# A change to a kernel

A Trainium2 kernel in raw Bass. Each change is traced through the code before it is run; then its result is given, and at the end why.

## The inputs

From the reference program:

~~~python
kernel_name = 'mk_gnn_resnorm_d1_gnn_r8_40db97'
~~~

The reference program's inputs, by name, type and shape:

~~~text
x: float32 [6250, 128]
src: int32 [100000]
dst: int32 [100000]
edge_type_8: int32 [100000]
node_type_8: int32 [6250]
L0_gnn_w_comp_k: float32 [8, 4]
L0_gnn_w_basis_k: float32 [4, 16384]
L0_gnn_w_comp_q: float32 [8, 4]
L0_gnn_w_basis_q: float32 [4, 16384]
L0_gnn_w_comp_v: float32 [8, 4]
L0_gnn_w_basis_v: float32 [4, 16384]
L0_gnn_w_comp_a: float32 [8, 4]
L0_gnn_w_basis_a: float32 [4, 16384]
L0_gnn_relation_pri: float32 [8, 8]
L0_gnn_relation_att: float32 [8, 8, 16, 16]
L0_gnn_relation_msg: float32 [8, 8, 16, 16]
L0_gnn_loop_weight: float32 [128, 128]
L0_gnn_bias: float32 [128]
~~~

## The kernel

This version passes the check below. Parts that the changes do not touch are left out, as marked.

~~~python
import concourse.bass as bass
from concourse import mybir
from contextlib import ExitStack
def graph_transformer_layer(
    nc: bass.Bass,
    x: bass.AP,
    src: bass.AP,
    dst: bass.AP,
    edge_type: bass.AP,
    node_type: bass.AP,
    comp_k: bass.AP,
    basis_k: bass.AP,
# ... lines 13 to 24 left out
):
    f32, i32, bf16 = mybir.dt.float32, mybir.dt.int32, mybir.dt.bfloat16
    ALU, ACT, AX = mybir.AluOpType, mybir.ActivationFunctionType, mybir.AxisListType
    P = 128
    N, D = x.shape
    E = src.shape[0]
    T, H, DK, _ = rel_att.shape
    NB = comp_k.shape[1]
# ... lines 33 to 35 left out
    BLOCKS = -(-N // P)
    NP = BLOCKS * P
    CB = 7
    CHUNKS = BLOCKS // CB
    CN = CB * P
    HALF = CN // 2
    assert CHUNKS * CB == BLOCKS and CN % 2 == 0 and HALF <= 512
    G = 32
    NBATCH = G // 4
    IL = 16
    IH = G // IL
    TROWS = 112
    TPR = 7
    TILES = TROWS * TPR
# ... lines 50 to 52 left out
    assert -(-E // P) <= TILES and TILES + BLOCKS - 1 <= P * TPR
    GROUPS = -(-(TILES + BLOCKS - 1) // G)
    IPR = 7
    ITEMS = P * IPR
    assert GROUPS * G <= ITEMS and GROUPS % 2 == 0
    W = D + H
# ... lines 59 to 62 left out
    WORK = 4 * P + 2 * 4 * P + 2 * 4 * D + WR * 4 * W + 2 * IH * P + 3 * IH * P
# ... lines 64 to 71 left out
    with ctx:
        def sb(name, shape, dt=f32):
            return ctx.enter_context(nc.sbuf_tensor(name, shape, dt))
        def pb(name):
            return ctx.enter_context(nc.psum_tensor(name, [P, 512], f32))
        def sem(name):
            return ctx.enter_context(nc.semaphore(name))
        ident = sb("ident", [P, P])
        ones = sb("ones", [1, P])
        lane = sb("lane", [P, P])
        item_no = sb("item_no", [P, IPR])
        type_no = sb("type_no", [96, 1])
        Ba = sb("Ba", [P, NB, D])
        Wl = sb("Wl", [P, D])
# ... lines 86 to 92 stand in the diff
        rows_idx = sb("rows_idx", [P, ITEMS], i32)
        iblk = sb("iblk", [1, ITEMS], i32)
        carries = sb("carries", [1, ITEMS])
        carry = sb("carry", [1, 3 * ITEMS], bf16)
        car = carry[:, :].rearrange("p (k i) -> p k i", k=3)
        kv = sb("kv", [P, 2 * G * 2 * D])
        onehot = sb("onehot", [P, 2 * G * P])
        work = sb("work", [P, WORK])
        seg = sb("seg", [P, 2 * (IH * P + 1)])
        rows8 = sb("rows8", [1, 3 * H * G])
        end_run = sb("end_run", [1, 2 * H * G + 2])
        end_out = sb("end_out", [1, 2 * H * G])
        run_top = sb("run_top", [1, 4 * H])
        cols = sb("cols", [P, 4])
        rise = sb("rise", [P, H])
        pair = sb("pair", [P, 2 * D])
        idx_now = [sb(f"idx_now{r}", [P, G], i32) for r in range(2)]
# ... lines 110 to 120 left out
        wv = s2.take(WR * 4 * W).rearrange("p (r u w) -> p r u w", r=WR, u=4)
# ... lines 122 to 125 left out
        s1 = Space(kv, 2 * G * 2 * D)
        x_in = [s1.take(CN) for _ in range(2)]
        xT = s1.take(CN)
# ... lines 129 to 131 left out
        w1 = Space(work, WORK)
        ntype = [w1.take(CN, 96).bitcast(i32) for _ in range(2)]
        is_type = [w1.take(CN // 2, 96).bitcast(bf16) for _ in range(2)]
        Bkv = w1.take(NB * 2 * D).rearrange("p (b k d) -> p b k d", b=NB, k=2)
        pri = w1.take(T)
        comp = w1.take(4 * NB, 96)
        comp_r = w1.take(4 * NB, 96)
        comp_p = w1.take(3 * 2 * NB, 96).bitcast(bf16).rearrange("p (k j) -> p k j", k=3)
        comp_s = w1.take(2 * NB, 96).bitcast(bf16)
        bias_in = w1.take(D, 96)
        bias_p = w1.take(3 * D // 2, 96).bitcast(bf16).rearrange("p (k d) -> p k d", k=3)
        h1 = Space(onehot, 2 * G * P)
        att = h1.take(T * RW)
        msg = h1.take(T * RW)
        coef_kv = h1.take(BLOCKS * 2 * NB)
# ... lines 147 to 173 left out
        x3 = [s3.take(CN) for _ in range(2)]
        base3 = [s3.take(CN) for _ in range(2)]
        y = [s3.take(CN) for _ in range(2)]
        yo = s3.take(CN)
# ... lines 178 to 180 left out
        stats = s3.take(CB * 6).rearrange("p (c k) -> p c k", c=CB)
        mv = s3.take(CB * 2).rearrange("p (c k) -> p c k", c=CB)
        rstd = s3.take(CB)
        shift = s3.take(CB)
        eps = s3.take(1)
        h3 = Space(onehot, 2 * G * P)
        anb = [h3.take(NB * CN).rearrange("p (b n) -> p b n", b=NB) for _ in range(2)]
        PB = [pb(f"pb{i}") for i in range(8)]
# ... lines 189 to 235 left out
        s_gathered = [[sem(f"s_gathered{r}_{b}") for b in range(NBATCH)] for r in range(2)]
# ... lines 237 to 240 left out
        s_edge_queries = sem("s_edge_queries")
# ... lines 242 to 253 left out
        s_weighted = sem("s_weighted")
        s_item_sums = sem("s_item_sums")
        s_pair_loaded = sem("s_pair_loaded")
        s_pair_turned = sem("s_pair_turned")
        s_pairT_copied = sem("s_pairT_copied")
        s_base_made = sem("s_base_made")
        s_base_copied = sem("s_base_copied")
# ... lines 261 to 266 stand in the diff
        s_products_copied = sem("s_products_copied")
        s_block_multiplied = sem("s_block_multiplied")
        s_residual = sem("s_residual")
        s_stats = sem("s_stats")
        s_mean_var = sem("s_mean_var")
        s_deviation = sem("s_deviation")
        s_inverse_deviation = sem("s_inverse_deviation")
        s_shift = sem("s_shift")
        s_normalised = sem("s_normalised")
        s_stored = sem("s_stored")
        block = ctx.enter_context(nc.Block())
        TERMS = 2 * NB
        XU = ((0, 4), (4, CB))
        def slot_uses(slot):
            return len(range(slot, BLOCKS, SLOTS))
        def copied(n):
            return n * RG + (RG if n < BLOCKS - 1 else 2)
# ... lines 284 to 287 left out
        TILES_AT, STARTS_AT, BIAS_AT, QUERIES_AT = 4, 8, 24, BLOCKS - 4
# ... lines 289 to 293 left out
        PAIRS = GROUPS - 1
        assert BLOCKS == 2 * PAIRS - 1
        BASE_BANK = 6
        TURN_PAIR_AT, BASE_PAIR_AT = 3, 6
        SUMS = [[12, 13], [14, 15]] + [[2 * k, 2 * k + 1] for k in range(6)]
        ADDS = [[11, 12], [13, 14, 15], [0]] + [[2 * k - 1, 2 * k] for k in range(1, 6)]
# ... lines 300 to 306 stand in the diff
        QBANK = [4, 5, 6, 7, 0, 1, 3]
        QGROUPS = [(0, 2), (2, 4), (4, CB)]
        mark = {}
        def weights_of(b):
# ... lines 311 to 316 stand in the diff
            if known(base) and base * per + k <= 0:
                return
            engine.wait_ge(s, base * per + k)
        def hold(engine):
            engine.wait_ge(s_const, 8)
        def hold_apart(engine):
            engine.sem_inc(s_hold, 1)
        @block.vector
        def _(dve):
# ... lines 326 to 343 left out
            did(v.tensor_tensor(comp_r, comp, comp_p[:, 0, :], ALU.subtract))
            did(v.tensor_copy(comp_p[:, 1, :], comp_r))
            did(v.tensor_tensor(comp_r, comp_r, comp_p[:, 1, :], ALU.subtract))
# ... lines 347 to 354 left out
            def terms(n):
# ... lines 356 to 358 left out
                for b in range(NB):
                    if b % 2 == 0:
                        dve.wait_ge(s_projected, n * 2 + b // 2 + 1)
                    for kind in range(2):
# ... lines 363 to 365 left out
                        if b == 0:
                            v.tensor_scalar(o, of, c, None, ALU.mult).then_inc(s_terms, 1)
                        else:
                            dve.wait_ge(s_terms, n * TERMS + 2 * (b - 1) + kind + 1)
                            v.scalar_tensor_tensor(o, of, c, o, ALU.mult, ALU.add).then_inc(s_terms, 1)
# ... lines 371 to 387 left out
            def starts():
                dve.wait_ge(s_tile_blocks_in, 16)
                tn = tfl[:, TILES:2 * TILES]
                v.tensor_tensor_scan(tcmp, tn, tn, 0.0, ALU.add, ALU.max).then_inc(s_scan, 1)
            def item_column(k):
                dve.wait_ge(s_pair_made, k + 1)
                v.tensor_reduce(fc[:, 0:2, k], pairs[k % 2].rearrange("p (a t) -> p a t", a=2), AX.X,
                                ALU.add).then_inc(s_column, 1)
# ... lines 396 to 412 left out
                    did(v.tensor_copy(bias3[32 * k:32 * k + 32, :], bias_p[32 * k:32 * k + 32, k, :]), "bias")
# ... lines 414 to 452 left out
            last = BLOCKS - 1
            for g in range(2, RG):
                dve.wait_ge(s_table_product, last * RG + g + 1)
                after(dve, s_table_stored[last % SLOTS], last // SLOTS, 16, 0)
                v.tensor_copy(stage_of(last, g), bank_of(g)).then_inc(s_table_split, 1)
            def combine(ch):
                for c0, c1 in QGROUPS:
                    for b in range(1, NB):
                        for c in range(c0, c1):
                            if b == 1:
                                dve.wait_ge(s_q_first, ch * CB + c + 1)
                            else:
                                dve.wait_ge(s_q_terms, (ch * CB + c0) * (NB - 1) + (b - 2) * (c1 - c0) + c - c0 + 1)
                            o = q_all[:, bass.ds((ch * CB + c) * D, D)]
                            v.scalar_tensor_tensor(o, PB[QBANK[c]][:, b * D:(b + 1) * D],
                                                   coef_q[:, bass.ds((ch * CB + c) * NB + b, 1)], o,
                                                   ALU.mult, ALU.add).then_inc(s_q_terms, 1)
# ... lines 470 to 475 left out
            def products(g, par, use, b):
                dve.wait_ge(s_gathered[par][b], use * 64 + 64)
                dve.wait_ge(s_edge_queries, g * NBATCH + b + 1)
# ... lines 479 to 481 left out
            def scores(g, par, b):
                dve.wait_ge(s_products, g * NBATCH + b + 1)
# ... lines 484 to 486 left out
                v.tensor_reduce(sc[:, :, l0:l0 + 4].rearrange("p h l -> p l h"),
                                prod[:, b % 2, :, :].rearrange("p u (h k) -> p u h k", h=H),
                                AX.X, ALU.add).then_inc(s_scores, 1)
# ... lines 490 to 497 left out
            def maxima(g, par, use):
# ... lines 499 to 515 left out
                def carried():
# ... lines 517 to 527 left out
                    step(v.tensor_tensor_scan(behind[:, ::-1], rows8[:, 3 * HG - 1:2 * HG - 1:-1],
                                              PB[7][0:1, 2 * HG - 1:HG - 1:-1], 0.0, ALU.add, ALU.max))
                    ready()
                    into = rows8[:, HG:2 * HG]
                    step(v.tensor_tensor(eout[:, 0, :, :, :], by_row(end_run[:, 0:HG]), by_row(into), ALU.add))
                    step(v.tensor_tensor(eout[:, 1, :, :, :], by_row(end_run[:, HG + 2:2 * HG + 2]),
                                         by_row(rows8[:, HG + 1:2 * HG + 1]), ALU.add))
                    ready()
                    step(v.tensor_tensor(eout[:, 0, 0, :, 0], run_in, r8[:, 1, :, 0], ALU.add))
                    step(v.memset(eout[:, 1, IH - 1, :, IL - 1:IL], -BIG))
                    assert k[0] == MX_CARRY
                def tops():
# ... lines 540 to 546 left out
                    step(v.tensor_tensor_scan(fwd, sg[:, 0:L], eT, 0.0, ALU.add, ALU.max))
                    ready()
                    step(v.tensor_tensor_scan(bwd[:, ::-1], sg[:, L:0:-1], fwd[:, ::-1], 0.0,
                                              ALU.add, ALU.max))
                    assert k[0] == MX_TOP
                def differences():
                    dve.wait_ge(s_tops_turned, g + 1)
                    step(v.tensor_tensor(diff, score[:, par, :], topT, ALU.subtract))
                    assert k[0] == MX_DIFF
                    step(v.tensor_tensor(delta, run_in, topT[0:1, 0:H * IL:IL], ALU.subtract))
                    ready()
                    v.tensor_copy(run_out, ahead[:, G - 1::G])
                    step(v.tensor_scalar(delta, delta, carries[0:1, bass.ds(g * G, 1)], None, ALU.mult))
                    assert k[0] == MX
                return scans, carried, tops, differences
            def weigh(g, par, b):
                dve.wait_ge(s_weights, g * NBATCH + wave_of[b][1] + 1)
                rows = rows_of(par, b)[:, :, D:2 * D]
                w = wv[:, b % WR, :, :]
                v.tensor_tensor(w[:, :, 0:D].rearrange("p u (h k) -> p u h k", h=H),
                                rows.rearrange("p u (h k) -> p u h k", h=H),
                                weights_of(b).unsqueeze(3).broadcast_to([P, 4, H, DK]), ALU.mult)\
                    .then_inc(s_weighted, 1)
            def blocks_of(g, i, count):
                return nc.values_load_multi_w_load_instructions(
                    iblk[0:1, bass.ds(g * G + i, count)], engines=(dve.engine,), min_val=0,
                    max_val=BLOCKS - 1, skip_runtime_bounds_check_because="clamped when written")[1]
            def rescale(g):
                (blk,) = blocks_of(g, 0, 1)
                a = agg[:, bass.ds(blk * W, W)]
                dve.wait_ge(s_rise, g + 1)
                after(dve, s_added, g, G, 0)
                v.tensor_tensor(a[:, 0:D].rearrange("p (h k) -> p h k", h=H),
                                a[:, 0:D].rearrange("p (h k) -> p h k", h=H),
                                rise[:, :].unsqueeze(2).broadcast_to([P, H, DK]), ALU.mult)\
# ... lines 582 to 588 stand in the diff
                blks = blocks_of(g, first, len(halves) * 2)
# ... lines 590 to 597 stand in the diff
            def merge(a, b):
                for k in range(max(len(a), len(b))):
                    for steps in (a, b):
                        if k < len(steps):
                            steps[k]()
            def group(g, par, use, prev):
                p, gp = 1 - par, g - 1
                scans, carried, tops, differences = maxima(gp, p, use if par else use - 1) if prev else [lambda: 0] * 4
                for s in range(NBATCH):
# ... lines 607 to 610 left out
                    elif s == 0:
                        late = adding(g - 2, ADDS[0]) if prev == 2 else [lambda: 0] * 4
# ... lines 613 to 620 left out
                    elif s == 1:
                        mine()
                        late = adding(g - 2, ADDS[1]) if prev == 2 else [lambda: 0] * 6
# ... lines 624 to 632 left out
                    else:
                        extra = [lambda b=b: weigh(gp, p, b) for b in WEIGHS[s]]
                        adds = adding(gp, ADDS[s])
                        if s == 2:
# ... lines 637 to 640 left out
                            merge(adds, [my_scores])
                        else:
                            merge(adds, [mine] + extra + [my_scores])
            dve.wait_ge(s_stage0, STAGE0)
            group(0, 0, 0, 0)
            group(1, 1, 0, 1)
            with dve.Fori(1, GROUPS // 2) as it:
                group(it * 2, 0, it, 2)
                group(it * 2 + 1, 1, it, 2)
# ... lines 650 to 665 stand in the diff
                ins.then_inc(s, 1)
# ... lines 667 to 672 stand in the diff
                chained(v.tensor_tensor(factor[par], rden.unsqueeze(1).broadcast_to([P, NB, CB, H]),
# ... lines 674 to 680 stand in the diff
                                             factor[par][:, b, c0:c1].unsqueeze(3).broadcast_to([P, c1 - c0, H, DK]),
                                             ALU.mult)
                    pr.then_inc(s_products_made, 1)
            def residual(ch, par):
                after(dve, s_normalised, ch - 1, CB, 0)
                for h, (c0, c1) in enumerate(((0, 4), (4, CB))):
                    dve.wait_ge(s_block_multiplied, ch * CB + c1)
                    v.scalar_tensor_tensor(y[par][:, c0 * D:c1 * D], PB[4 + 2 * par + h][:, 0:(c1 - c0) * D],
                                           0.0, x3[par][:, c0 * D:c1 * D], ALU.max, ALU.add)\
                        .then_inc(s_residual, 1)
                    dve.wait_ge(s_residual, ch * 2 + h + 1)
                    for c in range(c0, c1):
                        v.bn_stats(stats[:, c, :], y[par][:, c * D:(c + 1) * D]).then_inc(s_stats, 1)
                dve.wait_ge(s_stats, ch * CB + CB)
                after(dve, s_normalised, ch, CB, 0)
# ... lines 696 to 715 stand in the diff
            products3(0, 0)
            stage3(0, 0, first=True)
            stage3(1, 1)
# ... lines 719 to 726 stand in the diff
                after(sp, s_x_turned, ch - 1, 2, 0)
                rest = N - (CHUNKS - 1) * CN - (CB - 1) * P if ch == CHUNKS - 1 else P
                xi = x_in[ch % 2].rearrange("p (c d) -> p c d", c=CB)
                sp.dma_start(xi[:, 0:CB - 1, :],
                             x[ch * CN:ch * CN + (CB - 1) * P, :].rearrange("(c p) d -> p c d", p=P))\
                    .then_inc(s_x_loaded[ch % 2], 16)
                sp.dma_start(xi[0:rest, CB - 1, :], x[ch * CN + (CB - 1) * P:ch * CN + (CB - 1) * P + rest, :])\
                    .then_inc(s_x_loaded[ch % 2], 16)
            def types_chunk(ch):
# ... lines 736 to 738 left out
                many = N - (CHUNKS - 1) * CN if ch == CHUNKS - 1 else CN
                for k in range(3):
                    sp.dma_start(ntype[ch % 2][32 * k:32 * k + T, 0:many],
                                 node_type[ch * CN:ch * CN + many].rearrange("(a n) -> a n", a=1)
# ... lines 743 to 749 left out
            for kind, w in enumerate((basis_k, basis_v)):
# ... lines 751 to 759 left out
            def x_again(ch, par):
                after(sp, s_x_again_turned, ch - 1, CB, 0)
                hold(sp)
                rest = N - (CHUNKS - 1) * CN - (CB - 1) * P if known(ch) and ch == CHUNKS - 1 else P
                xi = x_q[par].rearrange("p (c d) -> p c d", c=CB)
                sp.dma_start(xi[:, 0:CB - 1, :],
                             x[bass.ds(ch * CN, (CB - 1) * P), :].rearrange("(c p) d -> p c d", p=P))\
                    .then_inc(s_x_again[par], 16)
                sp.dma_start(xi[0:rest, CB - 1, :], x[bass.ds(ch * CN + (CB - 1) * P, rest), :])\
                    .then_inc(s_x_again[par], 16)
            def indices(g, par):
                after(sp, s_scores, g - 2, NBATCH, NBATCH)
                hold(sp)
                sp.dma_start(idx_now[par][:, :], rows_idx[:, bass.ds(g * G, G)]).then_inc(s_indices[par], 16)
            def segments(g, par):
# ... lines 775 to 778 left out
                for i in range(IH):
                    sp.dma_start(seg3[:, i, :], item_bias[bass.ds(g * G + i * IL, IL), :]
                                 .rearrange("(a l) e -> a l e", a=1).broadcast_to([H, IL, P]))\
                        .then_inc(s_segments[par], 16)
            def load_pair(j):
# ... lines 784 to 789 left out
                else:
                    sp.dma_start(pair[0:N - j * 2 * P, 0:D], x[j * 2 * P:N, :]).then_inc(s_pair_loaded, 16)
# ... lines 792 to 806 left out
            for n in range(BLOCKS):
                ch = n // CB + 2
                if n % CB == 2 and ch < CHUNKS:
# ... lines 810 to 813 left out
                if n == BLOCKS - 1:
# ... lines 815 to 820 left out
            assert CHUNKS % 2 == 1
            with sp.Fori(1, CHUNKS // 2) as it:
                x_again(it * 2, 0)
                x_again(it * 2 + 1, 1)
            x_again(CHUNKS - 1, 0)
            load_pair(0)
            with sp.Fori(1, GROUPS // 2 - 1) as it:
# ... lines 828 to 835 left out
            for g in (GROUPS - 2, GROUPS - 1):
# ... lines 837 to 842 left out
            sp.wait_ge(s_weighted, (GROUPS - 1) * NBATCH)
            whole = BLOCKS - 1
            rest = N - whole * P
            def load(ch, par):
                after(sp, s_residual, ch - 1, 2, 0)
                hold(sp)
                last = known(ch) and ch == CHUNKS - 1
                n = CB - 1 if last else CB
                xc = x3[par].rearrange("p (c d) -> p c d", c=CB)
                sp.dma_start(xc[:, 0:n, :],
                             x[bass.ds(ch * CN, n * P), :].rearrange("(c p) d -> p c d", p=P))\
                    .then_inc(s_x3_loaded[par], 16)
                if last:
                    sp.dma_start(xc[0:rest, n, :], x[whole * P:N, :]).then_inc(s_x3_loaded[par], 16)
                sp.dma_start(base3[par].rearrange("p (c d) -> p c d", c=CB),
                             base_rows[bass.ds(ch * CN, CN), :].rearrange("(c p) d -> p c d", p=P))\
                    .then_inc(s_x3_loaded[par], 16)
# ... lines 860 to 872 stand in the diff
            with sp.Fori(0, CHUNKS // 2 - 1) as it:
                load(it * 2 + 2, 0)
                store(it * 2)
# ... lines 876 to 884 stand in the diff
            g_.memset(ident[:, :], 0.0).then_inc(s_const, 1)
            g_.memset(ones[:, :], 1.0).then_inc(s_const, 1)
            g_.iota(lane[:, :], [[1, P]], base=0, channel_multiplier=0,
                    allow_small_or_imprecise_dtypes=True).then_inc(s_const, 1)
            g_.iota(item_no[:, :], [[1, IPR]], base=0, channel_multiplier=IPR,
                    allow_small_or_imprecise_dtypes=True).then_inc(s_const, 1)
            for k in range(3):
                pool.wait_ge(s_const, 4 + k)
                g_.iota(type_no[32 * k:32 * k + 32, :], [[0, 1]], base=0, channel_multiplier=1,
                        allow_small_or_imprecise_dtypes=True).then_inc(s_const, 1)
            pool.wait_ge(s_const, 7)
            g_.affine_select(out=ident[:, :], in_=ident[:, :], compare_op=ALU.not_equal, fill=1.0,
# ... lines 897 to 920 left out
            for k in range(3):
                pool.dma_start(bias_in[32 * k:32 * k + 1, :], bias.rearrange("(a d) -> a d", a=1))\
# ... lines 923 to 931 left out
            did(g_.tensor_tensor(tstart, tcmp, tn, ALU.subtract))
            did(g_.tensor_tensor(tcmp, tb, tstart, ALU.subtract))
            did(g_.tensor_copy(tgap[:, 0:1], tcmp[:, 0:1]))
            did(g_.tensor_tensor(tgap[:, 1:TILES], tcmp[:, 1:TILES], tcmp[:, 0:TILES - 1], ALU.subtract))
# ... lines 936 to 958 left out
            did(g_.tensor_tensor(biasr[:, :, 1:P], lanes[:, :, 1:P], lanes[:, :, 0:P - 1], ALU.subtract))
            did(g_.memset(biasr[:, :, 0:1], 1.0))
            did(g_.tensor_scalar(biasr, biasr, 0.0, -BIG, ALU.is_gt, ALU.mult))
            pool.dma_start(item_bias.rearrange("(p c) e -> p c e", c=IPR), biasr).then_inc(s_item_starts, 16)
            for k in range(IPR):
                did(g_.tensor_scalar(lanes[:, k, :], lanes[:, k, :], -1.0, fc[:, 5, k:k + 1],
                                     ALU.mult, ALU.add))
            did(g_.tensor_copy(srcf, irows[:, :, 1, :]))
            did(g_.tensor_copy(etf, irows[:, :, 2, :]))
            did(g_.tensor_scalar(srcf, srcf, float(T), None, ALU.mult))
            g_.tensor_tensor(srcf, srcf, etf, ALU.add).then_inc(s_lanes_rows, 1)
# ... lines 970 to 972 left out
            last = ITEMS - 1
            it_, if_, il_ = krow[:, 0, :], krow[:, 1, :], krow[:, 2, :]
            did(g_.memset(carries[:, 0:1], 0.0))
            did(g_.tensor_tensor(carries[:, 1:], it_[:, 1:], it_[:, 0:last], ALU.subtract))
            did(g_.tensor_scalar(carries[:, 1:], carries[:, 1:], 1.0, None, ALU.is_equal))
            did(g_.tensor_tensor(it_[:, 1:], if_[:, 1:], il_[:, 0:last], ALU.subtract))
            did(g_.tensor_scalar(it_[:, 1:], it_[:, 1:], 0.0, None, ALU.is_equal))
            did(g_.tensor_tensor(carries[:, 1:], carries[:, 1:], it_[:, 1:], ALU.mult))
            did(g_.tensor_tensor(it_, if_, il_, ALU.subtract))
            did(g_.tensor_scalar(it_, it_, 0.0, None, ALU.is_equal))
            did(g_.tensor_tensor(if_, it_, carries[:, :], ALU.mult))
            did(g_.memset(il_[:, last:], 0.0))
            did(g_.tensor_tensor(il_[:, 0:last], it_[:, 0:last], carries[:, 1:], ALU.mult))
            for k, a in enumerate((if_, carries[:, :], il_)):
                did(g_.tensor_scalar(car[:, k, :], a, -1.0, BIG, ALU.add, ALU.mult))
            g_.memset(end_run[:, :], 0.0).then_inc(s_stage0, 1)
            g_.memset(run_top[:, :], 0.0).then_inc(s_stage0, 1)
            for r in range(2):
                g_.memset(seg[:, (r + 1) * (IH * P + 1) - 1:(r + 1) * (IH * P + 1)], -BIG)\
                    .then_inc(s_stage0, 1)
            pool.wait_ge(s_items_turned, 2 * IPR)
            g_.memset(agg[:, :], 0.0).then_inc(s_stage0, 1)
            for r in range(SLOTS):
                pool.wait_ge(s_table_stored[r], 16 * slot_uses(r))
            def gather(g, par, use):
                after(pool, s_indices[par], use, 16, 16)
                for b in range(NBATCH):
                    after(pool, s_weighted, g - 2, NBATCH, b + 1)
                    hold_apart(pool)
                    for u in range(4):
                        i = b * 4 + u
                        o = (par * G + i) * 2 * D
                        pool.indirect_dma_start(
                            out=kv[:, o:o + 2 * D], out_offset=None, in_=table,
                            in_offset=bass.IndirectOffsetOnAxis(ap=idx_now[par][:, i:i + 1], axis=0))\
                            .then_inc(s_gathered[par][b], 16)
            gather(0, 0, 0)
            gather(1, 1, 0)
# ... lines 1011 to 1016 stand in the diff
            act.wait_ge(s_setup, mark["comp_zero"])
            for k in range(3):
                for j, w in enumerate((comp_k, comp_v)):
                    act.dma_start(comp[32 * k:32 * k + T, j * NB:(j + 1) * NB], w).then_inc(s_comp_loaded, 16)
            act.wait_ge(s_setup, mark["rel_zero"])
            for h in range(H):
# ... lines 1023 to 1029 left out
            def copy_x(ch, u):
                c0, c1 = XU[u]
                act.wait_ge(s_x_turned, ch * 2 + u + 1)
                after(act, s_projected, (ch - 1) * CB + c1, 2, 0)
                a_.activation(xT[:, c0 * P:c1 * P], PB[0][:, 0:(c1 - c0) * P], ACT.Copy).then_inc(s_xT_copied, 1)
            def copy_coefs(ch):
                act.wait_ge(s_coef_product, ch + 1)
                each = (PB[7] if ch == 0 else PB[0])[:, 0:CB * 4 * NB].rearrange("p (c j) -> p c j", c=CB)
                for o, j0, j1 in ((coef_kv, 0, 2 * NB), (ca, 2 * NB, 3 * NB), (coef_q, 3 * NB, 4 * NB)):
                    w = (j1 - j0) * CB
                    cp = a_.activation(o[:, ch * w:(ch + 1) * w].rearrange("p (c j) -> p c j", c=CB),
                                       each[:, :, j0:j1], ACT.Copy)
                cp.then_inc(s_coef_copied, 1)
            def copy_kvT(n):
                act.wait_ge(s_kv_turned, n + 1)
                after(act, s_table_product, n - 1, RG, 0)
                a_.activation(kvT[:, n % 2, :, :].rearrange("p k n -> p (k n)"), PB[1][:, 0:2 * P], ACT.Copy)\
                    .then_inc(s_kvT_copied, 1)
            def copy_table(n, g):
                act.wait_ge(s_table_product, n * RG + g + 1)
                after(act, s_table_stored[n % SLOTS], n // SLOTS, 16, 0)
                a_.activation(stage_of(n, g), bank_of(g), ACT.Copy).then_inc(s_table_copied, 1)
            for n in range(BLOCKS + 2):
# ... lines 1053 to 1056 left out
                if 1 <= n <= BLOCKS:
                    copy_kvT(n - 1)
                if n < BLOCKS and at == 1:
                    copy_x(ch, 1)
                if ch + 1 < CHUNKS:
# ... lines 1062 to 1068 left out
            def copy_again(ch, u):
                c0, c1 = 4 * u, min(4 * u + 4, CB)
                act.wait_ge(s_x_again_turned, ch * CB + c1)
# ... lines 1072 to 1074 left out
            def query_first(ch, final=False):
                for c in range(CB):
                    act.wait_ge(s_q_product, ch * CB + c + 1)
                    hold(act)
                    a_.activation(q_all[:, bass.ds((ch * CB + c) * D, D)], PB[QBANK[c]][:, 0:D], ACT.Copy,
                                  scale=coef_q[:, bass.ds((ch * CB + c) * NB, 1)]).then_inc(s_q_first, 1)
                    if not final and c in (3, CB - 1):
                        copy_again(ch + 1, c // 4)
            def first_hot(b):
                after(act, s_one_hot, b, 1, 0)
                hold(act)
                for u in range(4):
                    square = a_.activation(sq[:, u, :], lane[:, :], ACT.Square,
                                           bias=neg_lane[:, bass.ds(b * 4 + u, 1)])
# ... lines 1089 to 1091 left out
                a_.activation(onehot[:, bass.ds(b * (4 * P), 4 * P)], sq[:, :, :].rearrange("p u e -> p (u e)"),
                              ACT.Relu, bias=1.0, scale=-1.0).then_inc(s_one_hot, 1)
            assert CHUNKS <= NBATCH
            act.wait_ge(s_table_product, BLOCKS * RG)
            act.wait_ge(s_items_copied, 2 * IPR)
            act.wait_ge(s_stage0, STAGE0)
            act.wait_ge(s_coef_copied, CHUNKS)
# ... lines 1099 to 1108 left out
            def one_hot(g, par, b):
                after(act, s_one_hot, g, NBATCH, b)
                hold(act)
                for u in range(4):
                    square = a_.activation(sq[:, u, :], lane[:, :], ACT.Square,
                                           bias=neg_lane[:, bass.ds(g * G + b * 4 + u, 1)])
                square.then_inc(s_squares, 1)
                act.wait_ge(s_squares, g * NBATCH + b + 1)
                after(act, s_item_sums, g - 2, 2 * NBATCH, 2 * b + 2)
                o = (par * G + b * 4) * P
                a_.activation(onehot[:, o:o + 4 * P], sq[:, :, :].rearrange("p u e -> p (u e)"), ACT.Relu,
                              bias=1.0, scale=-1.0).then_inc(s_one_hot, 1)
            def evacuate(g, b):
                act.wait_ge(s_one_hot_turned, g * NBATCH + b + 1)
# ... lines 1123 to 1132 left out
            def exponentials(g, b):
# ... lines 1134 to 1144 left out
                a_.activation(wv[:, b % WR, :, D:W], d, ACT.Exp).then_inc(s_weights, 1)
            def rise_exp(g):
                act.wait_ge(s_rise_placed, g + 1)
                after(act, s_rescaled, g, 2, 0)
                a_.activation(rise[:, :], PB[7][:, 8:8 + H], ACT.Exp).then_inc(s_rise, 1)
            def copy_pair(j):
                act.wait_ge(s_pair_turned, j + 1)
                w = pair_of(j) * P
                a_.activation(pair[:, 0:w], PB[BASE_BANK][:, 0:w], ACT.Copy).then_inc(s_pairT_copied, 1)
            def copy_base(j):
                act.wait_ge(s_base_made, j + 1)
                w = pair_of(j) * D
                a_.activation(pair[:, 0:w], PB[BASE_BANK][:, 0:w], ACT.Copy).then_inc(s_base_copied, 1)
            def group(g, par, prev, final=False):
                for s in range(NBATCH):
# ... lines 1160 to 1168 left out
                    if s + 2 < NBATCH:
                        evacuate(g, s + 2)
                    elif not final:
                        evacuate(g + 1, s + 2 - NBATCH)
                    if s + 3 < NBATCH:
                        if not (known(g) and g == 0):
                            one_hot(g, par, s + 3)
                    elif not final:
                        one_hot(g + 1, 1 - par, s + 3 - NBATCH)
# ... lines 1178 to 1181 left out
            act.wait_ge(s_q_terms, BLOCKS * (NB - 1))
# ... lines 1183 to 1186 left out
            with act.Fori(1, GROUPS // 2 - 1) as it:
                group(it * 2, 0, True)
                group(it * 2 + 1, 1, True)
            group(GROUPS - 2, 0, True)
            group(GROUPS - 1, 1, True, final=True)
            carry_terms(GROUPS - 1)
            exponentials(GROUPS - 1, 0)
            exponentials(GROUPS - 1, 1)
            rise_exp(GROUPS - 1)
            for b in range(2, NBATCH):
                exponentials(GROUPS - 1, b)
            def copy_products(ch, par, c):
                act.wait_ge(s_products_turned, ch * CB + c + 1)
                after(act, s_block_multiplied, ch, CB, c - 1)
                k = (par * CB + c) % 2
                a_.activation(anT[:, k, :, :].rearrange("p b n -> p (b n)"), PB[k][:, :], ACT.Copy)\
                    .then_inc(s_products_copied, 1)
# ... lines 1204 to 1209 stand in the diff
                    if c == 3 and not first:
                        deviation(ch - 1)
                if not final:
                    copy_products(ch + 1, 1 - par, 0)
            copy_products(0, 0, 0)
            stage3(0, 0, first=True)
            stage3(1, 1)
            with act.Fori(1, CHUNKS // 2) as it:
# ... lines 1218 to 1229 stand in the diff
            def turn_x(ch, u):
                if u == 0:
                    pe.wait_ge(s_x_loaded[ch % 2], ch // 2 * 32 + 32)
                bank_free()
                c0, c1 = XU[u]
                for c in range(c0, c1):
                    mm = t_.transpose(PB[0][:, (c - c0) * P:(c - c0 + 1) * P], x_in[ch % 2][:, c * D:(c + 1) * D],
# ... lines 1237 to 1277 left out
            def table_rows(n):
                pe.wait_ge(s_kvT_copied, n + 1)
                for kind, rel in enumerate((att, msg)):
# ... lines 1281 to 1331 left out
            pe.wait_ge(s_coef_copied, CHUNKS)
            pe.wait_ge(s_table_copied, copied(BLOCKS - 1))
# ... lines 1334 to 1344 left out
            pe.wait_ge(s_q_terms, BLOCKS * (NB - 1))
# ... lines 1346 to 1348 left out
            def turn(g, par, b):
                pe.wait_ge(s_one_hot, g * NBATCH + b + 1)
# ... lines 1351 to 1355 left out
            def queries(g, b):
                blks = nc.values_load_multi_w_load_instructions(
                    iblk[0:1, bass.ds(g * G + b * 4, 4)], engines=(pe.engine,), min_val=0,
                    max_val=BLOCKS - 1, skip_runtime_bounds_check_because="clamped when written")[1]
                pe.wait_ge(s_spread_copied, g * NBATCH + b + 1)
# ... lines 1361 to 1364 left out
                mm.then_inc(s_edge_queries, 1)
            def turn_scores(g, par):
                pe.wait_ge(s_scores, g * NBATCH + NBATCH)
# ... lines 1368 to 1398 left out
            def sums(g, par, k, banks=SBANKS):
                b, h = k // 2, k % 2
                pe.wait_ge(s_weighted, g * NBATCH + b + 1)
# ... lines 1402 to 1420 left out
            def group(g, par, prev, final=False):
                gp, p = g - 1, 1 - par
                for s in range(NBATCH):
# ... lines 1424 to 1437 left out
                    if s < 2:
                        halves = SUMS[s] if prev == 2 else []
                        whose = (g - 2, par)
                    else:
                        halves = SUMS[s] if prev else []
                        whose = (gp, p)
                    for k in halves[0:1]:
                        sums(*whose, k)
                    if s + 1 < NBATCH:
                        queries(g, s + 1)
                    elif not final:
# ... lines 1449 to 1453 left out
                    for k in halves[1:]:
# ... lines 1455 to 1459 left out
            pe.wait_ge(s_setup, mark["bias"])
            group(0, 0, 0)
            group(1, 1, 1)
            with pe.Fori(1, GROUPS // 2 - 1) as it:
                group(it * 2, 0, 2)
                group(it * 2 + 1, 1, 2)
            group(GROUPS - 2, 0, 2)
            group(GROUPS - 1, 1, 2, final=True)
            g = GROUPS - 1
# ... lines 1469 to 1477 left out
            pe.wait_ge(s_products, GROUPS * NBATCH)
            for k in range(2 * NBATCH):
                sums(g, 1, k, LAST_SBANKS)
            def turn_products(ch, par, c):
                if c == 0:
                    pe.wait_ge(s_products_made, 1 if known(ch) and ch == 0 else ch + 2)
                if known(ch) and ch == 0 and c == FIRST_PART:
# ... lines 1485 to 1490 left out
            def stage3(ch, par, use, final=False):
                for c in range(CB):
                    if c + 1 < CB:
                        turn_products(ch, par, c + 1)
                    elif not final:
                        turn_products(ch + 1, 1 - par, 0)
                    if c % 4 == 0:
# ... lines 1498 to 1504 stand in the diff
                        mm = t_.matmul(o, anT[:, (par * CB + c) % 2, b, :], Ba[:, b, :],
                                       start=False, stop=(b == NB - 1))
                    mm.then_inc(s_block_multiplied, 1)
            turn_products(0, 0, 0)
            stage3(0, 0, 0)
            stage3(1, 1, 0)
            with pe.Fori(1, CHUNKS // 2) as it:
                stage3(it * 2, 0, it)
                stage3(it * 2 + 1, 1, it)
            stage3(CHUNKS - 1, 0, CHUNKS // 2, final=True)
# ... lines 1515 to 1535 left out
~~~

## The check

Each version is built for the chip and then run in the instruction-level simulator with its race detector on. The run must end, and the outputs must be finite and agree with the reference within bounds. A version can fail by a data race, a semaphore race, a deadlock, NaN or inf, wrong values, a read of memory that it has not written, or a refusal by the build. The simulator fills memory that was never written with NaN and refuses most reads of bytes that still belong to an earlier tile.

## Change 1, to the kernel above

~~~diff
--- before.py
+++ after.py
@@ -86,7 +86,9 @@
         bias_ones = sb("bias_ones", [96, D // 2 + P // 2])
         bias3 = bias_ones[:, 0:D // 2].bitcast(bf16)
         ones3 = bias_ones[:, D // 2:D // 2 + P // 2].bitcast(bf16)
-        q_all = sb("q_all", [P, BLOCKS * D])
+        q_store = sb("q_store", [P, BLOCKS * W])
+        q_all = q_store[:, 0:BLOCKS * D]
+        agg2 = q_store[:, :]
         agg = sb("agg", [P, BLOCKS * W])
         ca = sb("ca", [P, BLOCKS * NB])
         neg_lane = sb("neg_lane", [P, ITEMS])
@@ -261,6 +263,8 @@
         s_base_stored = sem("s_base_stored")
         s_added = sem("s_added")
         s_x3_loaded = [sem(f"s_x3_loaded{r}") for r in range(2)]
+        s_second_zeroed = sem("s_second_zeroed")
+        s_merged = sem("s_merged")
         s_factors = sem("s_factors")
         s_products_made = sem("s_products_made")
         s_products_turned = sem("s_products_turned")
@@ -300,7 +304,7 @@
         SBANKS = [4, 5]
         LAST_SBANKS = [4, 5, 0, 2, 3]
         FIRST_PART = 3
-        SPLIT = 4
+        LAST_PARTS = ((0, 4), (4, 6), (6, CB))
         WEIGHS = [[], [], [0, 1], [2], [3], [4], [5, 6], [7]]
         wave_of = {b: (w[0], w[-1]) for w in WEIGHS for b in w}
         STAGE0 = 5
@@ -311,6 +315,10 @@
             return PB[1][:, b % 2 * 4 * H:(b % 2 + 1) * 4 * H].rearrange("p (u h) -> p u h", u=4)
         def pair_of(j):
             return 1 if known(j) and j == PAIRS - 1 else 2
+        def last_out(c, n):
+            if c == CB - 1:
+                return PB[6][:, 0:D]
+            return PB[4 + c // 4][:, c % 4 * D:(c % 4 + n) * D]
         def known(g):
             return isinstance(g, int)
         def after(engine, s, base, per, k):
@@ -582,7 +590,7 @@
                     .then_inc(s_rescaled, 1)
                 v.tensor_tensor(a[:, D:W], a[:, D:W], rise[:, :], ALU.mult).then_inc(s_rescaled, 1)
                 dve.wait_ge(s_rescaled, g * 2 + 2)
-            def adding(g, halves, banks=SBANKS):
+            def adding(g, halves, banks=SBANKS, sides=(agg,)):
                 if not halves:
                     return []
                 first = halves[0] * 2
@@ -590,8 +598,11 @@
                 def add(i):
                     if i % 2 == 0:
                         dve.wait_ge(s_item_sums, g * 2 * NBATCH + i // 2 + 1)
-                    after(dve, s_added, g, G, i)
-                    a = agg[:, bass.ds(blks[i - first] * W, W)]
+                    if i > 0 and len(sides) == 2:
+                        after(dve, s_added, g, G, i - 1)
+                    else:
+                        after(dve, s_added, g, G, i)
+                    a = sides[i % len(sides)][:, bass.ds(blks[i - first] * W, W)]
                     v.tensor_tensor(a, a, PB[banks[i // 2 % len(banks)]][:, (i % 2) * 256:(i % 2) * 256 + W],
                                     ALU.add).then_inc(s_added, 1)
                 return [lambda i=i: add(i) for i in range(first, first + len(halves) * 2)]
@@ -650,16 +661,18 @@
             g = GROUPS - 1
             late = adding(g - 1, ADDS[0] + ADDS[1])
             for k, steps in enumerate(maxima(g, 1, GROUPS // 2 - 1)):
+                steps()
                 late[2 * k]()
                 late[2 * k + 1]()
-                steps()
             late[8]()
             late[9]()
             weigh(g, 1, 0)
             rescale(g)
             weigh(g, 1, 1)
+            dve.wait_ge(s_second_zeroed, 1)
             for b in range(NBATCH):
-                merge(adding(g, range(2 * b, 2 * b + 2), LAST_SBANKS), [lambda: weigh(g, 1, b + 2)] if b + 2 < NBATCH else [])
+                merge(adding(g, range(2 * b, 2 * b + 2), LAST_SBANKS, (agg, agg2)),
+                      [lambda: weigh(g, 1, b + 2)] if b + 2 < NBATCH else [])
             dve.wait_ge(s_added, GROUPS * G)
             v.memset(eps, EPS)
             def chained(ins, s, base, k):
@@ -667,6 +680,18 @@
                 dve.wait_ge(s, base + k)
             def products3(ch, par):
                 ag = agg[:, bass.ds(ch * (CB * W), CB * W)].rearrange("p (c w) -> p c w", c=CB)
+                ag2 = agg2[:, bass.ds(ch * (CB * W), CB * W)].rearrange("p (c w) -> p c w", c=CB)
+                def join(k, c0, c1, w0, w1):
+                    v.tensor_tensor(ag[:, c0:c1, w0:w1], ag[:, c0:c1, w0:w1], ag2[:, c0:c1, w0:w1], ALU.add)\
+                        .then_inc(s_merged, 1)
+                begun = known(ch) and ch == 0
+                if begun:
+                    join(0, 0, CB, D, W)
+                    join(1, 0, FIRST_PART, 0, D)
+                    dve.wait_ge(s_merged, 1)
+                else:
+                    join(0, 0, CB, 0, W)
+                    dve.wait_ge(s_merged, ch + 3)
                 chained(v.tensor_scalar(rden, ag[:, :, D:W], 1e-30, None, ALU.max), s_factors, ch * V3, 1)
                 chained(v.reciprocal(rden, rden), s_factors, ch * V3, 2)
                 cab = ca[:, bass.ds(ch * (CB * NB), CB * NB)].rearrange("p (c b) -> p b c", b=NB)
@@ -674,7 +699,12 @@
                                         cab.unsqueeze(3).broadcast_to([P, NB, CB, H]), ALU.mult),
                         s_factors, ch * V3, V3)
                 after(dve, s_products_turned, ch - 1, CB, 0)
-                for c0, c1 in ((0, FIRST_PART), (FIRST_PART, CB)) if known(ch) and ch == 0 else ((0, CB),):
+                if begun:
+                    dve.wait_ge(s_merged, 2)
+                for c0, c1 in ((0, FIRST_PART), (FIRST_PART, CB)) if begun else ((0, CB),):
+                    if begun and c0 > 0:
+                        join(2, c0, c1, 0, D)
+                        dve.wait_ge(s_merged, 3)
                     for b in range(NB):
                         pr = v.tensor_tensor(anb[par][:, b, c0 * D:c1 * D].rearrange("p (c h k) -> p c h k", c=c1 - c0, h=H),
                                              ag[:, c0:c1, 0:D].rearrange("p c (h k) -> p c h k", h=H),
@@ -696,20 +726,42 @@
                 hold_apart(dve)
                 for c in range(CB):
                     v.bn_aggr(mv[:, c, :], stats[:, c, :]).then_inc(s_mean_var, 1)
-            def normalise(ch, par, cs=range(CB)):
+            def normalise(ch, par):
                 dve.wait_ge(s_deviation, ch + 1)
                 v.reciprocal(rstd, rstd).then_inc(s_inverse_deviation, 1)
                 dve.wait_ge(s_inverse_deviation, ch + 1)
-                if len(cs) < CB:
-                    v.scalar_tensor_tensor(shift, mv[:, :, 0], -1.0, rstd, ALU.mult, ALU.mult).then_inc(s_shift, 1)
                 after(dve, s_stored, ch, 16, 0)
-                for c in cs:
+                for c in range(CB):
                     v.tensor_scalar(yo[:, c * D:(c + 1) * D], y[par][:, c * D:(c + 1) * D],
                                     mv[:, c, 0:1], rstd[:, c:c + 1], ALU.subtract, ALU.mult)\
                         .then_inc(s_normalised, 1)
-            def stage3(ch, par, first=False, final=False):
-                if not final:
-                    products3(ch + 1, 1 - par)
+            def finish(ch, par):
+                yl = y[par]
+                for h, (c0, c1) in enumerate(LAST_PARTS):
+                    dve.wait_ge(s_block_multiplied, ch * CB + c1)
+                    o = last_out(c0, c1 - c0)
+                    v.scalar_tensor_tensor(yl[:, c0 * D:c1 * D], o, 0.0, x3[par][:, c0 * D:c1 * D],
+                                           ALU.max, ALU.add).then_inc(s_residual, 1)
+                    dve.wait_ge(s_residual, ch * 2 + h + 1)
+                    for c in range(c0, c1):
+                        v.bn_stats(stats[:, c, :], yl[:, c * D:(c + 1) * D]).then_inc(s_stats, 1)
+                    dve.wait_ge(s_stats, ch * CB + c1)
+                    for c in range(c0, c1):
+                        v.bn_aggr(mv[:, c, :], stats[:, c, :]).then_inc(s_mean_var, 1)
+                    dve.wait_ge(s_deviation, ch + h + 1)
+                    v.reciprocal(rstd[:, c0:c1], rstd[:, c0:c1]).then_inc(s_inverse_deviation, 1)
+                    dve.wait_ge(s_inverse_deviation, ch + h + 1)
+                    if h == 1:
+                        v.scalar_tensor_tensor(shift[:, c0:c1], mv[:, c0:c1, 0], -1.0, rstd[:, c0:c1],
+                                               ALU.mult, ALU.mult).then_inc(s_shift, 1)
+                        continue
+                    dve.wait_ge(s_stored, ch * 16)
+                    for c in range(c0, c1):
+                        v.tensor_scalar(yo[:, c * D:(c + 1) * D], yl[:, c * D:(c + 1) * D],
+                                        mv[:, c, 0:1], rstd[:, c:c + 1], ALU.subtract, ALU.mult)\
+                            .then_inc(s_normalised, 1)
+            def stage3(ch, par, first=False):
+                products3(ch + 1, 1 - par)
                 if not first:
                     normalise(ch - 1, 1 - par)
                 residual(ch, par)
@@ -719,8 +771,9 @@
             with dve.Fori(1, CHUNKS // 2) as it:
                 stage3(it * 2, 0)
                 stage3(it * 2 + 1, 1)
-            stage3(CHUNKS - 1, 0, final=True)
-            normalise(CHUNKS - 1, 0, range(SPLIT))
+            normalise(CHUNKS - 2, 1)
+            dve.wait_ge(s_normalised, (CHUNKS - 1) * CB)
+            finish(CHUNKS - 1, 0)
         @block.sync
         def _(sp):
             def x_chunk(ch):
@@ -860,13 +913,9 @@
             def store(ch):
                 sp.wait_ge(s_normalised, ch * CB + CB)
                 hold(sp)
-                last = known(ch) and ch == CHUNKS - 1
-                n = CB - 1 if last else CB
                 oc = yo.rearrange("p (c d) -> p c d", c=CB)
-                sp.dma_start(out[bass.ds(ch * CN, n * P), :].rearrange("(c p) d -> p c d", p=P),
-                             oc[:, 0:n, :]).then_inc(s_stored, 16)
-                if last:
-                    sp.dma_start(out[whole * P:N, :], oc[0:rest, n, :]).then_inc(s_stored, 16)
+                sp.dma_start(out[bass.ds(ch * CN, CN), :].rearrange("(c p) d -> p c d", p=P),
+                             oc[:, :, :]).then_inc(s_stored, 16)
             assert CHUNKS % 2 == 1
             load(0, 0)
             load(1, 1)
@@ -876,9 +925,18 @@
                 load(it * 2 + 3, 1)
                 store(it * 2 + 1)
             load(CHUNKS - 1, 0)
-            for ch in range(CHUNKS - 3, CHUNKS):
+            for ch in range(CHUNKS - 3, CHUNKS - 1):
                 store(ch)
-            sp.wait_ge(s_stored, 16 * (CHUNKS + 1))
+            ch, c1 = CHUNKS - 1, LAST_PARTS[0][1]
+            oc = yo.rearrange("p (c d) -> p c d", c=CB)
+            sp.wait_ge(s_normalised, ch * CB + c1)
+            sp.dma_start(out[ch * CN:ch * CN + c1 * P, :].rearrange("(c p) d -> p c d", p=P),
+                         oc[:, 0:c1, :]).then_inc(s_stored, 16)
+            sp.wait_ge(s_normalised, ch * CB + CB)
+            sp.dma_start(out[ch * CN + c1 * P:whole * P, :].rearrange("(c p) d -> p c d", p=P),
+                         oc[:, c1:CB - 1, :]).then_inc(s_stored, 16)
+            sp.dma_start(out[whole * P:N, :], oc[0:rest, CB - 1, :]).then_inc(s_stored, 16)
+            sp.wait_ge(s_stored, 16 * (CHUNKS + 2))
         @block.gpsimd
         def _(pool):
             g_ = nc.gpsimd
@@ -1011,6 +1069,8 @@
             with pool.Fori(1, GROUPS // 2) as it:
                 gather(it * 2, 0, it)
                 gather(it * 2 + 1, 1, it)
+            pool.wait_ge(s_edge_queries, GROUPS * NBATCH)
+            g_.memset(agg2, 0.0).then_inc(s_second_zeroed, 1)
         @block.scalar
         def _(act):
             a_ = nc.scalar
@@ -1204,6 +1264,17 @@
             def deviation(ch):
                 act.wait_ge(s_mean_var, ch * CB + CB)
                 a_.activation(rstd, mv[:, :, 1], ACT.Sqrt, bias=eps[:, 0:1]).then_inc(s_deviation, 1)
+            def finish(ch, par):
+                for h, (c0, c1) in enumerate(LAST_PARTS):
+                    act.wait_ge(s_mean_var, ch * CB + c1)
+                    a_.activation(rstd[:, c0:c1], mv[:, c0:c1, 1], ACT.Sqrt, bias=eps[:, 0:1])\
+                        .then_inc(s_deviation, 1)
+                    if h == 1:
+                        act.wait_ge(s_shift, 1)
+                        act.wait_ge(s_stored, ch * 16)
+                        for c in range(c0, c1):
+                            a_.activation(yo[:, c * D:(c + 1) * D], y[par][:, c * D:(c + 1) * D], ACT.Identity,
+                                          bias=shift[:, c:c + 1], scale=rstd[:, c:c + 1]).then_inc(s_normalised, 1)
             def stage3(ch, par, first=False, final=False):
                 for c in range(1, CB):
                     copy_products(ch, par, c)
@@ -1218,12 +1289,7 @@
                 stage3(it * 2, 0)
                 stage3(it * 2 + 1, 1)
             stage3(CHUNKS - 1, 0, final=True)
-            deviation(CHUNKS - 1)
-            act.wait_ge(s_shift, 1)
-            act.wait_ge(s_stored, (CHUNKS - 1) * 16)
-            for c in range(SPLIT, CB):
-                a_.activation(yo[:, c * D:(c + 1) * D], y[0][:, c * D:(c + 1) * D], ACT.Identity,
-                              bias=shift[:, c:c + 1], scale=rstd[:, c:c + 1]).then_inc(s_normalised, 1)
+            finish(CHUNKS - 1, 0)
         @block.tensor
         def _(pe):
             t_ = nc.tensor
@@ -1498,7 +1564,10 @@
                         after(pe, s_residual, ch - 1, 2, 0)
                     if c == 0:
                         pe.wait_ge(s_x3_loaded[par], (use + 1) * 32 + (16 if known(ch) and ch == CHUNKS - 1 else 0))
-                    o = PB[4 + 2 * par + c // 4][:, c % 4 * D:(c % 4 + 1) * D]
+                    last = known(ch) and ch == CHUNKS - 1
+                    o = last_out(c, 1) if last else PB[4 + 2 * par + c // 4][:, c % 4 * D:(c % 4 + 1) * D]
+                    if last and c == CB - 1:
+                        pe.wait_ge(s_residual, (ch - 1) * 2 + 1)
                     t_.matmul(o, ident[:, :], base3[par][:, c * D:(c + 1) * D], start=True, stop=False)
                     pe.wait_ge(s_products_copied, ch * CB + c + 1)
                     for b in range(NB):
~~~

### Trace

1. Hunks, in order:
   - `q_all` becomes a view of `q_store` [P, BLOCKS*W]; `agg2` is the whole of it.
   - `s_second_zeroed` and `s_merged` are new. `LAST_PARTS` replaces `SPLIT`.
   - `last_out` maps last-chunk outputs to PB4, PB5 and PB6.
   - `adding` gains `sides` and a looser `s_added` wait.
   - The tail of DVE runs `steps()` before the late adds, waits for the zeroing, and alternates agg and agg2.
   - `products3` joins agg2 into agg.
   - `normalise` loses `cs`; DVE `finish` handles the last chunk in three parts.
   - SP stores the last chunk with three DMAs. Pool zeroes agg2. ACT gets `finish`. PE uses `last_out` and waits on `s_residual`.

2. Sizes. `BLOCKS == 2 * PAIRS - 1`, seven blocks per chunk and the GROUPS formula fit GROUPS = 26, BLOCKS = 49, CHUNKS = 7. The layouts give D = 128, NB = 4 and, from `H*IL`, H = 8, so W = 136. The growth is 49*8*4 = 1568 B per partition. Is there room?
   - Setup and constants (ident, ones, lane, item_no, type_no, Ba, Wl, bias_ones): 4640.
   - q_store and agg: 53312. ca: 784. neg_lane, rows_idx, iblk, carries: 14336. carry: 5376.
   - kv: 65536. onehot: 32768. seg through idx_now: 10688.
   - These come to 187440.
   - work is 15360 + 2176*WR, and WR is left out. A ring of 4 divides the 8 batches and gives 24064, for 211504 against about 208 KiB by the Trainium skill's SBUF page. That fits by about 1,200 B, but WR and any further allocation are unseen.

3. Zeroing agg2. Could the memset hit q_all while it is being read? Pool waits `s_edge_queries` >= 208. Each `mm.then_inc(s_edge_queries, 1)` closes a batch, and the Trainium skill's tensor engine page says matmuls complete in program order. The q_all writers precede PE through `s_q_terms`. Pool reaches the memset after its last gather, which needs weights of group 23. DVE waits `s_second_zeroed` >= 1 after the scores of group 25 were traced, so no cycle appears. All 6664 words are written before any add.

4. Alternating adds. Item i uses side i%2.
   - i=0 waits 800. i=1 waits 800 too, but writes agg2.
   - i=2 waits 801, so item 0 is done. i=31 waits 830, so items 0..29 are done.
   
   The last add on the same side is i-2, so a repeated block is covered. Rescale touches agg only, agg2 starts at zero, and a sum of two partials is linear. PE's banks are still freed by in-order `s_added`.

5. The reorder in the tail. `late` holds items 22..31 of group 24, for sums 11..15. Previously late[0..1] preceded `scans`; now they follow it, late[2..3] follow `carried`, and so on. Could PE hold back something `carried` or `tops` needs behind a sum that waits for those adds? With two banks, sum 13 waits for add 11 and sum 14 for add 12. One cycle would be sum 14 placed before the transfer that `carried` awaits. PE's lines 1469 to 1477 are left out, so this stays open; nothing printed makes the cycle. On data, `carried`, `tops` and `differences` touch score rows while the adds touch agg and PB4/PB5, so swapping them leaves values alone.

6. `products3`.
   - Chunk 0: join 0 covers columns D:W, join 1 blocks 0..2. The wait for 1 precedes the denominator and the wait for 2 the first products. Join 2 on blocks 3..6 has its wait for 3 before the second part.
   - Chunk 1: one join brings 4, waited as ch+3 = 4. Chunk 6: 9 and 9.
   
   `dve.wait_ge(s_added, GROUPS * G)` precedes every join. Join 2 writes blocks 3..6 while products of 0..2 may run: disjoint. Both inputs start at partition 0, so no quadrant trouble.

7. PSUM of the last chunk, ch=6, par=0. Blocks 0..3 go to PB4, 4 and 5 to PB5 columns 0:256, 6 to PB6 columns 0:128. Chunk 5 (par 1) used PB6 for blocks 0..3. Is PB6 free? PE waits `s_residual` >= 5*2+1 = 11, the count of chunk 5's first half, whose instruction read PB6. The second half reads PB7, another bank. While DVE reads PB5 for part 1 (`s_block_multiplied` >= 48), PE writes PB6. PB4 and PB5 were freed at 10. No collision.

8. DVE `finish` buffers. The removed `residual(6)` carried waits on `s_normalised`; the new line waits for 42, all of chunk 5. That frees y[0], mv and rstd. stats was read by chunk 5's bn_aggr, complete before ACT's deviation(5), on which `normalise(5)` waited. Counts: residual 13, 14, 15; stats 46, 48, 49; mean_var the same on ACT; deviation 7, 8, 9 after deviation(5) made 6; inverse 7, 8, 9. All match. rstd and mv slices of different parts are disjoint.

9. Is `s_normalised` >= 46 ambiguous, since both DVE and ACT increment it? ACT's blocks 4 and 5 need `s_shift`, issued on DVE after the four part-0 instructions. The Trainium skill calls VectorE's queue strict FIFO, though DRAIN is no data fence. The increments are attached to the instructions themselves, and the deviation and inverse waits sit between. DVE's sixth block comes after too, so part 0 supplies 43..46.

10. `s_stored`. Six earlier stores make 96. DVE waits 96 before part 0, and the part-0 store follows from that. ACT's wait for 96 runs after `s_shift`, hence after DVE saw 96; the part-0 store's increments cannot stand in for store 5. The yo slices 4:6 and 6 are disjoint from the DMA in flight. The last wait is 16*9 = 144 = 6+3 stores. Rows: 5376..5888, then 5888..6144 (two blocks), then the rest.

11. Liveness of the end. ACT's deviation(5) stands after copy_products(6,3); PE reaches that without needing `normalise(5)`, since block 6's wait for 11 comes from `residual(5)`. `products3(6)` runs in stage3(5). No cycle. `hold_apart` now increments `s_hold` once less; no printed line waits on it.

12. Weighing: no printed line fails. The riskiest new access is PE's write of PB6 for block 48, closed by `pe.wait_ge(s_residual, (ch - 1) * 2 + 1)`. The residual doubts are the unseen PE tail in step 5 (a deadlock) and the tight space in step 2. The forecast is a pass.

Verdict before the run: it passes the check (chance of passing: 77 in 100).

### Result

The version passed the check.

## Why change 1 passed

A near version failed with a data race:

~~~text
PsumBankConflict: PSUM bank conflict (core 0): DVE READ(pb5) and the earlier PE WRITE(pb5) both use PSUM bank 5, partitions 0-31, and nothing orders them: the earlier instruction is PE instruction #4220 and engine DVE is only synchronized with PE instructions through #4215.
Prior Instruction I-12571 :  PE Matmult out=[dt.float32@pb5_set+256:[[512, 128], [1, 128]]] in=[dt.float32@Ba_set+384:[[512, 128], [1, 128]], dt.float32@kv_set+6656:[[16384, 128], [1, 128]]] start_tensor_calc=False stop_tensor_calc=True tile_size=(128, 128) tile_position=(0, 0)  update:S[s_block_multiplied]++1
[cut]
~~~

From that version to this one:

~~~diff
--- before.py
+++ after.py
@@ -316,4 +316,8 @@
         def pair_of(j):
             return 1 if known(j) and j == PAIRS - 1 else 2
+        def last_out(c, n):
+            if c == CB - 1:
+                return PB[6][:, 0:D]
+            return PB[4 + c // 4][:, c % 4 * D:(c % 4 + n) * D]
         def known(g):
             return isinstance(g, int)
@@ -735,7 +739,6 @@
                 yl = y[par]
                 for h, (c0, c1) in enumerate(LAST_PARTS):
-                    n = c1 - c0
                     dve.wait_ge(s_block_multiplied, ch * CB + c1)
-                    o = PB[4 + 2 * par + c0 // 4][:, c0 % 4 * D:(c0 % 4 + n) * D]
+                    o = last_out(c0, c1 - c0)
                     v.scalar_tensor_tensor(yl[:, c0 * D:c1 * D], o, 0.0, x3[par][:, c0 * D:c1 * D],
                                            ALU.max, ALU.add).then_inc(s_residual, 1)
@@ -1562,5 +1565,8 @@
                     if c == 0:
                         pe.wait_ge(s_x3_loaded[par], (use + 1) * 32 + (16 if known(ch) and ch == CHUNKS - 1 else 0))
-                    o = PB[4 + 2 * par + c // 4][:, c % 4 * D:(c % 4 + 1) * D]
+                    last = known(ch) and ch == CHUNKS - 1
+                    o = last_out(c, 1) if last else PB[4 + 2 * par + c // 4][:, c % 4 * D:(c % 4 + 1) * D]
+                    if last and c == CB - 1:
+                        pe.wait_ge(s_residual, (ch - 1) * 2 + 1)
                     t_.matmul(o, ident[:, :], base3[par][:, c * D:(c + 1) * D], start=True, stop=False)
                     pe.wait_ge(s_products_copied, ch * CB + c + 1)
~~~

The fragile place is the last chunk's output split. With `LAST_PARTS = ((0, 4), (4, 6), (6, CB))`, DVE reads blocks 4 and 5 once `s_block_multiplied` reaches 6*7+6 = 48, while PE may already be computing block 6.

In the near version block 6 sat at `PB[4 + 2 * par + c // 4]`, bank 5, column 256. The message shows that write: `pb5_set+256`, moving operand `Ba_set+384` (b = 3), PE #4220. DVE was synchronized only through #4215. A block has five matmuls, so #4215 closes block 5. The DVE instruction is not printed; it is likely the part-1 `scalar_tensor_tensor`, since part 2 waits for 49.

Disjoint columns do not help. The Trainium skill's PSUM page says two engines on one bank and quadrant collide whatever the address, and the message applies that rule to bank 5, partitions 0-31.

Here `last_out` gives `PB[6][:, 0:D]` for block 6, on both PE and DVE. Bank 6 last held chunk 5's blocks 0 to 3; `pe.wait_ge(s_residual, (ch - 1) * 2 + 1)`, a wait for 11, holds PE until that half has been read. The older wait, 10 at c = 0 and c = 4, covers only chunks 0 to 4 and would not free bank 6. A version with the new bank but without the wait for 11 was not run.

On a chip. No chip run of this version is shown, and a pass in the simulator leaves that open.

The trace in hindsight. The forecast was right. Step 7 decided it: block 6 in bank 6, the wait for 11, and DVE's part-1 read of bank 5 at 48 beside PE's write of bank 6. 

The recounts hold: 830 for add 31, joins 4 and 9, deviation 7 to 9, stores 16*9 = 144.

Step 5 left a deadlock open over the unprinted PE tail, and the run settles that it ends. Step 2 rested on a guessed `WR` of 4 and left-out allocations; the build accepted the space, though the true total stays unknown.

To carry over. When a PSUM read is split so that it starts before the producing engine has finished its group, check bank by bank, not column by column, that the blocks still being written are elsewhere. For each block moved to another bank, find the wait that covers that bank's previous reader.
